# A change to a kernel

A Trainium2 kernel in raw Bass. Each change is traced through the code before it is run; then its result is given, and at the end why.

## The inputs

The reference program's inputs, by name, type and shape:

~~~text
x: float32 [32, 32, 512]
ctx_768: float32 [32, 257, 384]
mask_BxS_bk0: bool [32, 32]
L0_xattn_Wq: float32 [512, 512]
L0_xattn_Wkv: float32 [1024, 384]
L0_attn_Wq: float32 [512, 1024]
L0_attn_bq: float32 [1024]
L0_attn_Wk: float32 [512, 1024]
L0_attn_bk: float32 [1024]
L0_attn_Wv: float32 [512, 1024]
L0_attn_bv: float32 [1024]
L0_attn_Wb: float32 [512, 16]
L0_attn_bb: float32 [16]
L0_attn_Wfd: float32 [512, 16]
L0_attn_bfd: float32 [16]
L0_attn_fast_decay_bias: float32 [16]
L0_attn_Wsd: float32 [512, 16]
L0_attn_bsd: float32 [16]
L0_attn_slow_decay_bias: float32 [16]
L0_attn_Wfg: float32 [512, 16]
L0_attn_bfg: float32 [16]
L0_attn_Wsg: float32 [512, 16]
L0_attn_bsg: float32 [16]
L0_attn_Wg: float32 [512, 1024]
L0_attn_bg: float32 [1024]
L0_attn_onorm_w: float32 [64]
L0_attn_Wo: float32 [1024, 512]
L0_attn_bo: float32 [512]
L0_attn_resonance_flux: float32 []
L0_ffn_router_w: float32 [512, 8]
L0_ffn_gate_proj: float32 [8, 512, 1408]
L0_ffn_up_proj: float32 [8, 512, 1408]
L0_ffn_down_proj: float32 [8, 1408, 512]
~~~

## The kernel

This version passes the check below. Parts that the changes do not touch are left out, as marked.

~~~python
from contextlib import ExitStack, contextmanager
import concourse.bass as bass
from concourse import mybir
F32 = mybir.dt.float32
F32R = mybir.dt.float32r
U8 = mybir.dt.uint8
I32 = mybir.dt.int32
ALU = mybir.AluOpType
ACT = mybir.ActivationFunctionType
AX = mybir.AxisListType
P = 128
B, N, C = 32, 32, 512
TOK = B * N
NT = TOK // P
BT = P // N
KC = C // P
M, CY = 257, 384
KY = CY // P
HX, DX = 16, 32
HG = P // DX
H, DK = 16, 64
# ... lines 22 to 30 stand in the diff
RING = 4
NB = -(-F // BLK)
TILES = (2 * TOK + E * (P - 1)) // P
NG = 5
EPS = 1e-5
@contextmanager
def cleared_semaphores(nc):
    made = []
    def sem(name):
        made.append(nc.alloc_semaphore(name))
        return made[-1]
# ... lines 42 to 44 left out
class Chain:
    def __init__(self, eng, sem):
        self.eng, self.sem, self.n, self.base = eng, sem, 0, 0
    def link(self, ins):
        self.n += 1
        ins.then_inc(self.sem, 1)
        self.eng.wait_ge(self.sem, self.base + self.n)
def layer_norm(nc, tag, x_nat, xnT, ident, psum, row_scale=None, residual_T=None, before=None, after=None, xn=None):
    with ExitStack() as ctx:
        sb = lambda name, shape: ctx.enter_context(nc.sbuf_tensor(tag + name, shape, F32))
        sem = lambda name: ctx.enter_context(nc.semaphore(tag + name))
        stats, mv = sb("stats", [P, NT, 6]), sb("mv", [P, NT, 2])
        var, std, rs = sb("var", [P, NT]), sb("std", [P, NT]), sb("rs", [P, NT])
        xn = xn if xn is not None else sb("xn", [P, NT, C])
        own, added, res_ready, var_ready, std_ready = sem("own"), sem("added"), sem("res"), sem("varr"), sem("stdr")
        xn_ready, tr_done, copied = sem("xnr"), sem("tr"), sem("cp")
        b = before or {}
        with nc.Block() as block:
            @block.sync
            def _(sp):
# ... lines 65 to 67 left out
            def _(pool):
# ... lines 69 to 71 left out
            def _(dve):
                ch = Chain(dve, own)
                if "vector" in b:
                    b["vector"](dve, ch)
                for t in range(NT):
                    if residual_T is not None:
                        dve.wait_ge(res_ready, t + 1)
                        nc.vector.tensor_tensor(x_nat[:, t, :], x_nat[:, t, :], psum[2 + t % 2], ALU.add).then_inc(added, 1)
                        dve.wait_ge(added, t + 1)
                    ins = nc.vector.bn_stats(stats[:, t, :], x_nat[:, t, :])
                ch.link(ins)
                for t in range(NT):
                    ins = nc.vector.bn_aggr(mv[:, t, :], stats[:, t, :])
# ... lines 85 to 94 left out
            def _(act):
# ... lines 96 to 102 left out
            def _(pe):
# ... lines 104 to 123 left out
def cross_attention(nc, d, ps, ident, x_nat, xnT, mask_scale):
    with ExitStack() as ctx:
        sb = lambda name, shape: ctx.enter_context(nc.sbuf_tensor(name, shape, F32))
        sem = lambda name: ctx.enter_context(nc.semaphore(name))
# ... lines 128 to 171 left out
        with nc.Block() as block:
            @block.tensor
            def _(pe):
                for i in range(2 * KC):
                    c, hf = i % KC, i // KC
# ... lines 177 to 192 left out
        sb = lambda name, shape: ctx.enter_context(nc.sbuf_tensor(name, shape, F32))
        sem = ctx.enter_context(cleared_semaphores(nc))
# ... lines 195 to 208 left out
        t_done, t_copied, o_done, o_taken, qb_done = sem("t_done"), sem("t_copied"), sem("o_done"), sem("o_taken"), sem("qb_done")
# ... lines 210 to 348 left out
def project(nc, d, ps, ident, xnT, v_nat):
    with ExitStack() as ctx:
        sb = lambda name, shape: ctx.enter_context(nc.sbuf_tensor(name, shape, F32))
        sem = lambda name: ctx.enter_context(nc.semaphore(name))
# ... lines 353 to 364 left out
        zeroed, consts, bias_done = sem("g_zeroed"), sem("p_consts"), sem("g_bias_done")
        pj_done, pj_used, sq_done, qq_mm, qq_used = sem("pj_done"), sem("pj_used"), sem("sq_done"), sem("qq_mm"), sem("qq_used")
# ... lines 367 to 372 left out
        with nc.Block() as block:
            @block.sync
            def _(sp):
# ... lines 376 to 400 left out
            def _(pool):
# ... lines 402 to 410 left out
            def _(pe):
                for hf in range(2):
                    cols = slice(hf * HALF, (hf + 1) * HALF)
# ... lines 414 to 437 left out
                    for t in range(hf * TH, (hf + 1) * TH):
                        tc = tile_cols(t)
                        for j in range(PAIRS):
# ... lines 441 to 445 left out
                            if j < 4:
                                for i in range(2):
                                    for a in range(2):
                                        rows = slice(a * DK, (a + 1) * DK)
                                        mm = pe.matmul(bank[a][:, i * 2 * P:(i + 1) * 2 * P], kqT[rows, 2 * j + i, 0, tc],
                                                       kqT[rows, 2 * j + i, :, tc], start=True, stop=True)
                            elif j < 6:
                                for i in range(4):
                                    for a in range(2):
                                        rows, c = slice(a * DK, (a + 1) * DK), (j - 4) * 4 + i
# ... lines 456 to 461 left out
            def take_pair(eng, copy, a, t, j):
# ... lines 463 to 468 left out
                if j == 6:
                    copy(v_nat[:, t, a * 512:(a + 1) * 512], bank).then_inc(used, 1)
                    return
                for b in range(BT):
                    rows = slice(b * N, (b + 1) * N)
# ... lines 474 to 479 left out
                    ins = copy(dst, src)
                ins.then_inc(used, 1)
            @block.vector
            def _(dve):
                dve.wait_ge(w_in[3], 16 * (2 * NG + 2))
                nc.vector.tensor_tensor(g_bias[:, :], g_bias[:, :], g_bias2[:, :], ALU.add).then_inc(bias_done, 1)
                for hf in range(2):
                    for c in range(HC):
                        dve.wait_ge(pj_used, hf * JOBS + HC + c + 1)
                        if hf * HC + c >= 2:
                            dve.wait_ge(qq_mm, hf * HC + c - 1)
                        nc.vector.tensor_tensor(q_sq[c % 2][:, :], kqT[:, c, 1, :], kqT[:, c, 1, :], ALU.mult).then_inc(sq_done, 1)
                    dve.wait_ge(qq_mm, (hf + 1) * HC)
                    nc.vector.tensor_copy(qq[:, hf * HALF:(hf + 1) * HALF], ps[6][0:H, :]).then_inc(qq_used, 1)
                    for t in range(hf * TH, (hf + 1) * TH):
# ... lines 495 to 497 left out
            def _(act):
                for hf in range(2):
                    cols = slice(hf * HALF, (hf + 1) * HALF)
                    if hf:
                        act.wait_ge(pair_done, hf * TH * PAIRS)
                    n = hf * JOBS
                    for part in (0, 1, 3, 2):
                        for c in range(HC if part < 3 else 1):
                            act.wait_ge(pj_done, n + 1)
                            if part == 3:
                                act.wait_ge(bias_done, 1)
                                nc.scalar.activation(gates[:, cols], ps[PJ_BANK[n % 3]][0:NG * H, :], ACT.Sigmoid,
                                                     bias=g_bias[:, 0:1]).then_inc(pj_used, 1)
                            else:
                                dst = vT[:, c, :] if part == 2 else kqT[:, c, part, :]
                                nc.scalar.activation(dst, ps[PJ_BANK[n % 3]], ACT.Silu,
                                                     bias=bias[:, part, c:c + 1]).then_inc(pj_used, 1)
                            n += 1
# ... lines 516 to 555 stand in the diff
            return ap.to_broadcast([P] + shape)
        with nc.Block() as block:
            @block.sync
            def _(sp):
# ... lines 560 to 711 stand in the diff
        sem = lambda name: ctx.enter_context(nc.semaphore(name))
        wg, wo = sb("wg", [P, KC, H * DK]), sb("wo", [P, HC, C])
# ... lines 714 to 726 stand in the diff
        with nc.Block() as block:
            @block.sync
            def _(sp):
                sp.dma_start(wg[:, :, :], d["Wg"].rearrange("(k p) n -> p k n", p=P)).then_inc(w_in, 16)
                sp.dma_start(bg[:, :], d["bg"]).then_inc(w_in, 16)
                sp.dma_start(wo[:, :, :], d["Wo"].rearrange("(c p) n -> p c n", p=P)).then_inc(w_in, 16)
                for a in range(2):
                    sp.dma_start(w_norm[a * DK:(a + 1) * DK, :], d["onorm_w"]).then_inc(w_in, 16)
                sp.dma_start(bo[:, :], d["bo"].to_broadcast([P, C])).then_inc(w_in, 16)
                for t in range(NT):
                    s = t % 2
                    if t >= 2:
# ... lines 739 to 750 stand in the diff
                nc.gpsimd.memset(eps[:, :], EPS).then_inc(consts, 1)
                pool.wait_ge(consts, 2)
                for a in range(2):
                    nc.gpsimd.memset(same_head[a * DK:(a + 1) * DK, a * DK:(a + 1) * DK], 1.0).then_inc(consts, 1)
            @block.tensor
            def _(pe):
                pe.wait_ge(w_in, 96)
                for n in range(2 * HC):
                    c, hf = n % HC, n // HC
                    if n >= 4:
                        pe.wait_ge(g_used, n - 3)
                    for k in range(KC):
                        mm = pe.matmul(ps[n % 4], wg[:, k, c * P:(c + 1) * P], xnT[:, k, hf * HALF:(hf + 1) * HALF],
                                       start=(k == 0), stop=(k == KC - 1))
                    mm.then_inc(g_done, 1)
                pe.wait_ge(g_used, 2 * HC)
# ... lines 767 to 793 stand in the diff
                        pe.matmul(ps[i], same_head[:, :], o_sq[:, 4 * i:4 * i + 4, :].rearrange("p c n -> p (c n)"),
                                  start=True, stop=True).then_inc(ss_done, 1)
                    pe.wait_ge(normed, t + 1)
                    for c in range(HC):
                        mm = pe.matmul(ps[2], o_g[:, c, :], wo[:, c, :], start=(c == 0), stop=(c == HC - 1))
                    mm.then_inc(y_done, 1)
            @block.scalar
            def _(act):
                act.wait_ge(w_in, 96)
                for n in range(2 * HC):
                    c, hf = n % HC, n // HC
                    act.wait_ge(g_done, n + 1)
# ... lines 806 to 814 stand in the diff
                    for a in range(2):
                        for i in range(2):
                            rows = slice(a * DK, (a + 1) * DK)
                            nc.scalar.activation(o_sq[rows, 4 * i:4 * i + 4, :].rearrange("p c n -> p (c n)"),
                                                 ps[4 + 2 * a + i][rows, :], ACT.Square).then_inc(o_squared, 1)
                    for i in range(2):
# ... lines 821 to 823 left out
                        nc.scalar.activation(o_rms[:, 4 * i:4 * i + 4, :].rearrange("p c n -> p (c n)"), ps[i], ACT.Sqrt,
                                             scale=1.0 / DK, bias=eps[:, 0:1]).then_inc(rms_done, 1)
            @block.vector
            def _(dve):
                dve.wait_ge(w_in, 96)
                dve.wait_ge(g_used, 2 * HC)
                for t in range(NT):
                    nc.vector.tensor_tensor(x_nat[:, t, :], x_nat[:, t, :], bo[:, :], ALU.add).then_inc(x_bias, 1)
                    dve.wait_ge(o_done, t + 1)
                    if t:
                        dve.wait_ge(y_done, t)
                    for a in range(2):
                        for i in range(2):
                            rows = slice(a * DK, (a + 1) * DK)
                            dve.wait_ge(o_squared, 4 * t + 2 * a + i + 1)
                            nc.vector.tensor_tensor(o_g[rows, 4 * i:4 * i + 4, :],
                                                    ps[4 + 2 * a + i][rows, :].rearrange("p (c n) -> p c n", c=4),
                                                    gT[rows, 4 * i:4 * i + 4, t * P:(t + 1) * P], ALU.mult).then_inc(o_gated, 1)
# ... lines 842 to 844 left out
                    dve.wait_ge(o_gated, 4 * (t + 1))
                    nc.vector.scalar_tensor_tensor(o_g[:, :, :], o_rms[:, :, :], w_norm[:, 0:1], o_g[:, :, :],
                                                   ALU.mult, ALU.mult).then_inc(normed, 1)
# ... lines 848 to 862 stand in the diff
        sb = lambda name, shape: ctx.enter_context(nc.sbuf_tensor(name, shape, F32))
        sem = lambda name: ctx.enter_context(nc.semaphore(name))
        router = sb("router", [P, KC, E])
        order = sb("order", [P, E])
        before_m, ones_m = sb("before_m", [P, P]), sb("ones_m", [P, P])
        lower8, steps, tile_no = sb("lower8", [P, E, E]), sb("steps", [P, NT]), sb("tile_no", [P, TILES])
# ... lines 869 to 872 left out
        spread, earlier, count = sb("spread", [P, NT, E, NT]), sb("earlier", [P, NT, E]), sb("count", [P, E])
        over, tiles, cube, start = sb("over", [P, E, NT]), sb("tiles", [P, E]), sb("cube", [P, E, E]), sb("start", [P, E])
        pos, picked = sb("pos", [P, NT, E]), sb("picked", [P, NT, E])
        slot_f, seen, which = sb("slot_f", [P, 2, NT]), sb("seen", [P, TILES, E - 1]), sb("which", [P, TILES])
        changed = sb("changed", [P, TILES])
        w_in, consts, scored, own, shifted, exp_done = sem("rt_in"), sem("rt_consts"), sem("scored"), sem("rt_own"), sem("shifted"), sem("rt_exp")
        counted, ranked, slots_ready, scattered = sem("counted"), sem("ranked"), sem("slots_ready"), sem("scattered")
        wide = lambda ap: ap[:, :, None].to_broadcast([P, NT, E])
        N_CONSTS = 4 + E + NT + (E - 1) + TILES
        with nc.Block() as block:
            @block.sync
            def _(sp):
                sp.dma_start(router[:, :, :], d["router_w"].rearrange("(k p) e -> p k e", p=P)).then_inc(w_in, 16)
            @block.gpsimd
            def _(pool):
# ... lines 888 to 902 left out
                for r in range(2):
                    for t in range(NT):
                        nc.gpsimd.indirect_dma_start(
                            out=d["x_slots"], out_offset=bass.IndirectOffsetOnAxis(ap=slot[:, r * NT + t:r * NT + t + 1], axis=0),
                            in_=xn3[:, t, :], in_offset=None).then_inc(scattered, 16)
                pool.wait_ge(scattered, 16 * 2 * NT)
            @block.tensor
            def _(pe):
# ... lines 911 to 921 left out
            def _(act):
# ... lines 923 to 925 left out
            def _(dve):
                link = Chain(dve, own).link
                tt, red = nc.vector.tensor_tensor, nc.vector.tensor_reduce
# ... lines 929 to 974 left out
def experts(nc, d, ps, ident, x_nat, slot, slot_w, tile_expert, out):
    with ExitStack() as ctx:
        sb = lambda name, shape, dt=F32: ctx.enter_context(nc.sbuf_tensor(name, shape, dt))
        sem = lambda name: ctx.enter_context(nc.semaphore(name))
# ... lines 979 to 994 left out
        summed, stored = sem("summed"), sem("stored")
# ... lines 996 to 999 left out
        with nc.Block() as block:
            @block.sync
            def _(sp):
# ... lines 1003 to 1090 left out
            def _(act):
# ... lines 1092 to 1145 left out
            def _(pool):
# ... lines 1147 to 1163 left out
            def _(dve):
                def split_x(s):
                    dve.wait_ge(xh_done, s + 1)
                    nc.vector.tensor_tensor(xl[s % 2][:, :, :].rearrange("p k n -> p (k n)"), ps[X_BANK],
                                            xh[s % 2][:, :, :].rearrange("p k n -> p (k n)").bitcast(F32),
                                            ALU.subtract).then_inc(xl_done, 1)
                def split_gate_up(n):
# ... lines 1171 to 1174 left out
                    nc.vector.tensor_tensor(gl[n % RING][:, :, :, 0:bw].rearrange("p k a f -> p (k a) f"),
                                            w_gu[:, :, :, b * BLK:b * BLK + bw].rearrange("p k a f -> p (k a) f"),
                                            gh[n % RING][:, :, :, 0:bw].rearrange("p k a f -> p (k a) f").bitcast(F32),
                                            ALU.subtract).then_inc(gl_done, 1)
# ... lines 1179 to 1181 left out
                for n in range(STEPS + 1):
# ... lines 1183 to 1191 left out
                    if n:
# ... lines 1193 to 1197 left out
                        nc.vector.tensor_tensor(hl[m % 2][:, 0:bw // P, :].rearrange("p c n -> p (c n)"),
                                                ps[H_BANK + m % 2][:, 0:bw],
                                                hh[m % 2][:, 0:bw // P, :].rearrange("p c n -> p (c n)").bitcast(F32),
                                                ALU.subtract).then_inc(hl_done, 1)
                    if n % NB == 2 and n // NB + 1 < TILES:
                        split_x(n // NB + 1)
                for t in range(NT):
                    dve.wait_ge(y_in[t], 32)
                    for r in range(2):
                        nc.vector.scalar_tensor_tensor(x_nat[:, t, :], yg[r][t][:, :], slot_w[:, r, t:t + 1], x_nat[:, t, :],
                                                       ALU.mult, ALU.add).then_inc(summed, 1)
                        dve.wait_ge(summed, 2 * t + r + 1)
def perceiver_layer(nc, d, out):
    with ExitStack() as ctx:
        sb = lambda name, shape, dt=F32: ctx.enter_context(nc.sbuf_tensor(name, shape, dt))
        ps = [ctx.enter_context(nc.psum_tensor(f"bank{i}", [P, 512], F32))[:, :] for i in range(8)]
        ident = sb("ident", [P, P])
        x_nat = sb("x_nat", [P, NT, C])
        mask_scale = sb("mask_scale", [P, NT])
        weight = sb("weight", [P, NT, E])
# ... lines 1218 to 1227 stand in the diff
    import concourse.bacc as bacc
    from concourse.bass_utils import run_bass_kernel_spmd as run
    a = {k: np.asarray(v) for k, v in inputs.items()}
    lay = np.ascontiguousarray
    arrays = {
        "x": lay(a["x"].reshape(TOK, C)),
# ... lines 1234 to 1241 left out
    for name in ("bq", "bk", "bv", "bg"):
        arrays[name] = lay(a["L0_attn_" + name].reshape(HC, P).T)
    for name in ("bb", "bfd", "bsd", "bfg", "bsg", "fast_decay_bias", "slow_decay_bias", "onorm_w"):
        arrays[name] = lay(a["L0_attn_" + name].reshape(-1, 1))
    arrays["bo"] = lay(a["L0_attn_bo"].reshape(1, C))
# ... lines 1247 to 1250 left out
    d = {k: nc.dram_tensor("in_" + k, v.shape, mybir.dt.from_np(v.dtype), kind="ExternalInput").ap()
         for k, v in arrays.items()}
    for name, shape in SCRATCH.items():
# ... lines 1254 to 1258 left out
~~~

## The check

Each version is built for the chip and then run in the instruction-level simulator with its race detector on. The run must end, and the outputs must be finite and agree with the reference within bounds. A version can fail by a data race, a semaphore race, a deadlock, NaN or inf, wrong values, a read of memory that it has not written, or a refusal by the build. The simulator fills memory that was never written with NaN and refuses most reads of bytes that still belong to an earlier tile.

## Change 1, to the kernel above

~~~diff
--- before.py
+++ after.py
@@ -22,9 +22,13 @@
 HC = H * DK // P
 HALF = TOK // 2
 TH = HALF // P
-BH = B // 2
-SG = BH * H // P
+SG = B * H // P
 BS = P // H
+W = 8
+NZ = 10
+PSI = 8
+PROD = 2 * SG * sum(W * min(x + W, N - 1) for x in range(0, N, W))
+CAP_SCALE = 1.0 / DK ** 2
 E, F = 8, 1408
 FC = F // P
 BLK = 256
@@ -516,40 +520,34 @@
                     for t in range(hf * TH, (hf + 1) * TH):
                         for j in range(PAIRS):
                             take_pair(act, nc.scalar.copy, 1, t, j)
-def recurrence(nc, d, hf):
+def recurrence(nc, d):
     with ExitStack() as ctx:
-        sb = lambda name, shape: ctx.enter_context(nc.sbuf_tensor(f"{name}_{hf}", shape, F32))
-        sem = lambda name: ctx.enter_context(nc.semaphore(f"{name}_{hf}"))
+        sb = lambda name, shape: ctx.enter_context(nc.sbuf_tensor(name, shape, F32))
+        sem = lambda name: ctx.enter_context(nc.semaphore(name))
         G = sb("r_gram", [P, SG, N, 3, N])
         gt = sb("r_gates", [P, SG, NG + 1, N])
-        kk = sb("r_kk", [P, SG, N, N, 2])
-        coef = sb("r_coef", [P, SG, N, 2 * N])
-        outw = sb("r_outw", [P, SG, 2 * N, N])
-        prod = sb("r_prod", [P, 2 * SG, N, 2 * N])
+        bk = sb("r_bk", [P, SG, N, N])
+        outw = sb("r_outw", [P, SG, N, N])
+        prod, q_prod = sb("r_prod", [P, PROD]), sb("r_qprod", [P, SG * N * N // 4])
         rkq, inv = sb("r_rkq", [P, SG, 2, N]), sb("r_inv", [P, SG, 2, N])
-        neg_beta = sb("r_nbeta", [P, SG, N])
-        cf = sb("r_cf", [P, SG, N, 9])
-        kap, tmp = sb("r_kap", [P, SG, N]), sb("r_tmp", [P, SG, N])
+        bk2, rho, kap, tmp = sb("r_bk2", [P, SG, N]), sb("r_rho", [P, SG, N]), sb("r_kap", [P, SG, N]), sb("r_tmp", [P, SG, N])
+        cf = prod[:, 0:SG * N * NZ].rearrange("p (s t k) -> p s t k", s=SG, t=N)
+        mix, wz = sb("r_mix", [P, 3, NZ]), sb("r_wz", [P, SG, N, 3, NZ])
         rf = sb("r_rf", [P, 1])
-        blank = sb("r_blank", [P, C]) if hf == 0 else None
-        mix = sb("r_mix", [P, 3, 9])
-        wz = sb("r_wz", [P, SG, N, 3, 9])
-        z = sb("r_z", [P, SG, 9])
-        phi = sb("r_phi", [P, SG, 2, 2 * N])
-        psi = [sb(f"r_psi{i}", [P, SG, 2, 2 * N]) for i in range(2)]
-        y = sb("r_y", [P, SG, 2, 2 * N])
-        pred = sb("r_pred", [P, 2 * SG, N])
-        vp = sb("r_vp", [P, 2 * SG, N])
-        dots = sb("r_dots", [P, SG, 3, N])
-        zz, n2 = sb("r_zz", [P, SG, 3, 9]), sb("r_n2", [P, SG, 3])
-        nm, root, c2 = sb("r_nm", [P, SG, 2]), sb("r_root", [P, SG, 2]), sb("r_c2", [P, SG, 3])
-        cap = [sb(f"r_cap{i}", [P, SG, 2]) for i in range(2)]
-        cd = sb("r_cd", [P, SG, 2])
-        cg, outs, outsum = sb("r_cg", [P, SG, 2]), sb("r_outs", [P, SG, 2, 2 * N]), sb("r_outsum", [P, SG, 2 * N])
-        loaded, own, pool_own, sq_ready, sq_done, nm_ready, root_ready = (
-            sem("r_loaded"), sem("r_own"), sem("r_pool"), sem("r_sqr"), sem("r_sqd"), sem("r_nmr"), sem("r_rootr"))
-        psi_ready, out_done, stored, zeroed, coef_ready = sem("r_psir"), sem("r_outd"), sem("r_stored"), sem("r_zeroed"), sem("r_coefr")
-        blanked, blank_out = sem("r_blanked"), sem("r_blank_out")
+        half_low = sb("r_half_low", [P, W, W])
+        blank = outw[:, 0, 0:C // N, :].rearrange("p j t -> p (j t)")
+        z, zz, n2 = sb("r_z", [P, NZ, SG]), sb("r_zz", [P, SG, 3, NZ]), sb("r_n2", [P, 3, SG])
+        phi, pr, vp = sb("r_phi", [P, 2, SG, N]), sb("r_pr", [P, 2, SG, N]), sb("r_vp", [P, 2, SG, N])
+        dots = sb("r_dots", [P, 2, 2, SG, N])
+        psi = [sb(f"r_psi{i}", [P, 2, SG, N]) for i in range(PSI)]
+        cap = [sb(f"r_cap{i}", [P, 2, SG]) for i in range(PSI)]
+        nm, root = sb("r_nm", [P, 2, SG]), sb("r_root", [P, 2, SG])
+        cd, cdd = sb("r_cd", [P, 2, SG]), sb("r_cdd", [P, 3, SG])
+        cg, outs, outsum = sb("r_cg", [P, 2, SG]), sb("r_outs", [P, 2, SG, N]), sb("r_outsum", [P, SG, N])
+        loaded, own, zeroed, masked, sq_ready, sq_done = (sem("r_loaded"), sem("r_own"), sem("r_zeroed"), sem("r_masked"),
+                                                          sem("r_sqr"), sem("r_sqd"))
+        bk_ready, q_own, psi_ready, out_done, stored = sem("r_bkr"), sem("r_qown"), sem("r_psir"), sem("r_outd"), sem("r_stored")
+        nm_ready, root_ready, blank_out = sem("r_nmr"), sem("r_rootr"), sem("r_blank_out")
         LOADS = 2 * SG * BS + 1
         POOL_STEPS = 4
         def bc(ap, shape):
@@ -560,152 +558,168 @@
                 sp.dma_start(rf[:, :], d["rf"].to_broadcast([P, 1])).then_inc(loaded, 16)
                 for s in range(SG):
                     for i in range(BS):
-                        b = (hf * SG + s) * BS + i
+                        b = s * BS + i
                         rows = slice(i * H, (i + 1) * H)
                         sp.dma_start(G[rows, s, :, :, :].rearrange("h i e n -> h i (e n)"),
                                      d["gram"][b * N:(b + 1) * N, :].rearrange("i (h e) -> h i e", h=H)).then_inc(loaded, 16)
                         sp.dma_start(gt[rows, s, :, :],
                                      d["gates"].rearrange("(g h) t -> h g t", h=H)[:, :, b * N:(b + 1) * N]).then_inc(loaded, 16)
-                if hf == 0:
-                    sp.wait_ge(blanked, 1)
-                    sp.dma_start(d["x_slots"].rearrange("(s p) c -> p s c", p=P),
-                                 blank[:, None, :].to_broadcast([P, TILES, C])).then_inc(blank_out, 16)
-                    sp.wait_ge(blank_out, 16)
-                sp.wait_ge(coef_ready, 1)
+                sp.wait_ge(zeroed, 3)
+                sp.dma_start(d["x_slots"].rearrange("(s p) c -> p s c", p=P),
+                             blank[:, None, :].to_broadcast([P, TILES, C])).then_inc(blank_out, 16)
+                sp.wait_ge(blank_out, 16)
                 sp.wait_ge(out_done, N * POOL_STEPS)
                 for s in range(SG):
-                    seq = slice((hf * SG + s) * P, (hf * SG + s + 1) * P)
-                    sp.dma_start(d["coef"][seq, :], coef[:, s, :, :].rearrange("p j m -> p (j m)")).then_inc(stored, 16)
-                    sp.dma_start(d["outw"][seq, :], outw[:, s, :, :].rearrange("p m t -> p (m t)")).then_inc(stored, 16)
-                sp.wait_ge(stored, 32 * SG)
+                    sp.dma_start(d["outw"][s * P:(s + 1) * P, :], outw[:, s, :, :].rearrange("p j t -> p (j t)")).then_inc(stored, 16)
+                sp.wait_ge(stored, 16 * SG)
             @block.gpsimd
             def _(pool):
-                nc.gpsimd.memset(coef[:, :, :, :], 0.0).then_inc(zeroed, 1)
+                nc.gpsimd.memset(half_low[:, :, :], 0.0).then_inc(masked, 1)
+                nc.gpsimd.memset(z[:, 0:NZ - 1, :], 0.0).then_inc(zeroed, 1)
+                nc.gpsimd.memset(z[:, NZ - 1:NZ, :], 1.0).then_inc(zeroed, 1)
+                pool.wait_ge(masked, 1)
+                for x in range(W):
+                    if x:
+                        nc.gpsimd.memset(half_low[:, x, 0:x], 1.0).then_inc(masked, 1)
+                    nc.gpsimd.memset(half_low[:, x, x:x + 1], 0.5).then_inc(masked, 1)
                 nc.gpsimd.memset(outw[:, :, :, :], 0.0).then_inc(zeroed, 1)
-                nc.gpsimd.memset(z[:, :, 0:8], 0.0).then_inc(zeroed, 1)
-                nc.gpsimd.memset(z[:, :, 8:9], 1.0).then_inc(zeroed, 1)
-                nc.gpsimd.memset(phi[:, :, :, :], 0.0).then_inc(zeroed, 1)
-                if hf == 0:
-                    nc.gpsimd.memset(blank[:, :], 0.0).then_inc(blanked, 1)
-                pool.wait_ge(zeroed, 5)
-                nc.gpsimd.memset(phi[:, :, 0, 0:2 * N:2], 1.0).then_inc(zeroed, 1)
-                nc.gpsimd.memset(phi[:, :, 1, 1:2 * N:2], 1.0).then_inc(zeroed, 1)
+                q_link = Chain(pool, q_own).link
+                pool.wait_ge(loaded, 16 * LOADS)
+                pool.wait_ge(bk_ready, 1)
+                for i in range(N - 1, 0, -1):
+                    n = N - i
+                    part = q_prod[:, 0:SG * i * n].rearrange("p (s j t) -> p s j t", s=SG, j=i)
+                    q_link(nc.gpsimd.tensor_tensor(part, bc(bk[:, :, i, 0:i][:, :, :, None], [SG, i, n]),
+                                                   bc(G[:, :, i, 1, i:N][:, :, None, :], [SG, i, n]), ALU.mult))
+                    q_link(nc.gpsimd.tensor_tensor(G[:, :, 0:i, 1, i:N], G[:, :, 0:i, 1, i:N], part, ALU.subtract))
+                pool.wait_ge(zeroed, 3)
+                pool.wait_ge(blank_out, 16)
                 for t in range(N):
-                    m = 2 * (t + 1)
+                    u, m, n = t % PSI, t + 1, t * POOL_STEPS
                     pool.wait_ge(psi_ready, t + 1)
-                    n = t * POOL_STEPS
-                    nc.gpsimd.tensor_tensor(cg[:, :, :], cap[t % 2][:, :, :], gt[:, :, 3:5, t], ALU.mult).then_inc(out_done, 1)
+                    nc.gpsimd.tensor_tensor(cg[:, :, :], cap[u][:, :, :], gt[:, :, 3:5, t].rearrange("p s e -> p e s"),
+                                            ALU.mult).then_inc(out_done, 1)
                     pool.wait_ge(out_done, n + 1)
-                    nc.gpsimd.tensor_tensor(outs[:, :, :, 0:m], psi[t % 2][:, :, :, 0:m], bc(cg[:, :, :, None], [SG, 2, m]),
+                    nc.gpsimd.tensor_tensor(outs[:, :, :, 0:m], psi[u][:, :, :, 0:m], bc(cg[:, :, :, None], [2, SG, m]),
                                             ALU.mult).then_inc(out_done, 1)
                     pool.wait_ge(out_done, n + 2)
-                    nc.gpsimd.tensor_tensor(outsum[:, :, 0:m], outs[:, :, 0, 0:m], outs[:, :, 1, 0:m], ALU.add).then_inc(out_done, 1)
+                    nc.gpsimd.tensor_tensor(outsum[:, :, 0:m], outs[:, 0, :, 0:m], outs[:, 1, :, 0:m], ALU.add).then_inc(out_done, 1)
                     pool.wait_ge(out_done, n + 3)
-                    nc.gpsimd.tensor_tensor(outw[:, :, 0:m, t].rearrange("p s (i k) -> p s i k", k=2),
-                                            outsum[:, :, 0:m].rearrange("p s (i k) -> p s i k", k=2),
-                                            bc(G[:, :, 0:t + 1, 1, t][:, :, :, None], [SG, t + 1, 2]), ALU.mult).then_inc(out_done, 1)
+                    nc.gpsimd.tensor_tensor(outw[:, :, 0:m, t], outsum[:, :, 0:m], G[:, :, 0:m, 1, t], ALU.mult).then_inc(out_done, 1)
             @block.scalar
             def _(act):
                 act.wait_ge(sq_ready, 1)
                 nc.scalar.activation(inv[:, :, :, :], rkq[:, :, :, :], ACT.Sqrt).then_inc(sq_done, 1)
                 for t in range(N):
                     act.wait_ge(nm_ready, t + 1)
-                    nc.scalar.activation(root[:, :, :], nm[:, :, :], ACT.Sqrt, scale=1.0 / DK ** 2).then_inc(root_ready, 1)
+                    nc.scalar.activation(root[:, :, :], nm[:, :, :], ACT.Sqrt).then_inc(root_ready, 1)
             @block.vector
             def _(dve):
-                ch = Chain(dve, own)
-                link = ch.link
+                link = Chain(dve, own).link
                 tt, ts, red = nc.vector.tensor_tensor, nc.vector.tensor_scalar, nc.vector.tensor_reduce
+                stt = nc.vector.scalar_tensor_tensor
                 Gf = G[:, :, :, :, :].rearrange("p s i e n -> p s (i e n)")
                 diag = lambda e: Gf[:, :, e * N:e * N + (N - 1) * (3 * N + 1) + 1:3 * N + 1]
+                beta, rk, rq = gt[:, :, 0, :], rkq[:, :, 0, :], rkq[:, :, 1, :]
                 dve.wait_ge(loaded, 16 * LOADS)
-                dve.wait_ge(zeroed, 7)
                 ts(rkq[:, :, 0, :], diag(0), 1e-6, None, ALU.add)
                 ts(rkq[:, :, 1, :], gt[:, :, NG, :], 1e-6, None, ALU.add).then_inc(sq_ready, 1)
                 rf1 = rf[:, 0:1]
-                ts(mix[:, 0, 2:3], rf1, 0.0, 1.0, ALU.mult, ALU.add)
-                ts(mix[:, 2, 4:5], rf1, 0.0, 1.0, ALU.mult, ALU.add)
-                ts(mix[:, 0, 3:4], rf1, 2.0, None, ALU.mult)
-                ts(mix[:, 2, 3:4], rf1, 2.0, None, ALU.mult)
-                ts(mix[:, 1, 2:3], rf1, 1.0, None, ALU.mult)
-                ts(mix[:, 1, 4:5], rf1, 1.0, None, ALU.mult)
-                tt(mix[:, 0, 4:5], rf1, rf1, ALU.mult)
-                tt(mix[:, 2, 2:3], rf1, rf1, ALU.mult)
-                link(ts(mix[:, 1, 3:4], rf1, rf1, 1.0, ALU.mult, ALU.add))
-                nc.vector.tensor_copy(mix[:, :, 5:8], mix[:, :, 2:5])
-                red(mix[:, :, 8:9], mix[:, :, 2:5], AX.X, ALU.add)
-                nc.vector.scalar_tensor_tensor(mix[:, :, 0], mix[:, :, 2], 2.0, mix[:, :, 3], ALU.mult, ALU.add)
-                link(nc.vector.scalar_tensor_tensor(mix[:, :, 1], mix[:, :, 4], 2.0, mix[:, :, 3], ALU.mult, ALU.add))
+                ts(mix[:, 0, 6:7], rf1, 0.0, 1.0, ALU.mult, ALU.add)
+                ts(mix[:, 2, 8:9], rf1, 0.0, 1.0, ALU.mult, ALU.add)
+                ts(mix[:, 0, 7:8], rf1, 2.0, None, ALU.mult)
+                ts(mix[:, 2, 7:8], rf1, 2.0, None, ALU.mult)
+                ts(mix[:, 1, 6:7], rf1, 1.0, None, ALU.mult)
+                ts(mix[:, 1, 8:9], rf1, 1.0, None, ALU.mult)
+                tt(mix[:, 0, 8:9], rf1, rf1, ALU.mult)
+                tt(mix[:, 2, 6:7], rf1, rf1, ALU.mult)
+                link(ts(mix[:, 1, 7:8], rf1, rf1, 1.0, ALU.mult, ALU.add))
+                red(mix[:, :, 9:10], mix[:, :, 6:9], AX.X, ALU.add)
+                ts(mix[:, :, 2:6:3], mix[:, :, 6:9:2], 2.0, None, ALU.mult)
+                nc.vector.tensor_copy(mix[:, :, 3], mix[:, :, 7])
+                nc.vector.tensor_copy(mix[:, :, 4], mix[:, :, 7])
+                link(stt(mix[:, :, 0], mix[:, :, 6], 2.0, mix[:, :, 7], ALU.mult, ALU.add))
+                link(stt(mix[:, :, 1], mix[:, :, 8], 2.0, mix[:, :, 7], ALU.mult, ALU.add))
+                ts(mix[:, :, 0:6], mix[:, :, 0:6], CAP_SCALE, None, ALU.mult)
+                link(ts(mix[:, :, 9:10], mix[:, :, 9:10], CAP_SCALE, None, ALU.mult))
                 dve.wait_ge(sq_done, 1)
                 link(nc.vector.reciprocal(rkq[:, :, :, :], inv[:, :, :, :]))
+                link(tt(rho[:, :, :], beta, rk, ALU.mult))
+                link(tt(bk2[:, :, :], rho[:, :, :], rk, ALU.mult))
+                for x in range(0, N, W):
+                    ins = tt(bk[:, :, x:x + W, 0:x + W], G[:, :, x:x + W, 0, 0:x + W], bc(bk2[:, :, x:x + W, None], [SG, W, x + W]), ALU.mult)
+                ins.then_inc(bk_ready, 1)
+                link(tt(kap[:, :, :], bk2[:, :, :], beta, ALU.mult))
+                link(tt(kap[:, :, :], kap[:, :, :], diag(0), ALU.mult))
+                tt(cf[:, :, :, 9], kap[:, :, :], diag(2), ALU.mult)
+                link(tt(tmp[:, :, :], beta, kap[:, :, :], ALU.subtract))
+                for x in range(2):
+                    link(tt(cf[:, :, :, x], tmp[:, :, :], rk, ALU.mult))
+                link(stt(tmp[:, :, :], beta, -2.0, kap[:, :, :], ALU.mult, ALU.add))
+                link(tt(tmp[:, :, :], tmp[:, :, :], rk, ALU.mult))
+                link(tt(tmp[:, :, :], tmp[:, :, :], rk, ALU.mult))
+                nc.vector.tensor_copy(cf[:, :, :, 2:6], bc(tmp[:, :, :, None], [SG, N, 4]))
+                for x in range(6, 9):
+                    ts(cf[:, :, :, x], beta, 0.0, 1.0, ALU.mult, ALU.add)
+                for x in range(2):
+                    nc.vector.tensor_copy(phi[:, x, :, :], rho[:, :, :])
+                    link(tt(gt[:, :, 3 + x, :], gt[:, :, 3 + x, :], rq, ALU.mult))
+                dve.wait_ge(masked, 2 * W)
+                for x in range(0, N, W):
+                    vv = G[:, :, x:x + W, 2, x:x + W]
+                    tt(vv, vv, bc(half_low[:, None, :, :], [SG, W, W]), ALU.mult)
                 for s in range(SG):
-                    kkq = G[:, s, :, 0:2, :]
-                    link(tt(kkq, kkq, bc(rkq[:, s, None, :, :], [N, 2, N]), ALU.mult))
-                    link(tt(kkq.rearrange("p i e n -> p i (e n)"), kkq.rearrange("p i e n -> p i (e n)"),
-                            bc(rkq[:, s, 0, :, None], [N, 2 * N]), ALU.mult))
-                    tt_last = nc.vector.tensor_copy(kk[:, s, :, :, :], bc(G[:, s, :, 0, :][:, :, :, None], [N, N, 2]))
-                beta = gt[:, :, 0, :]
-                link(tt(kap[:, :, :], beta, beta, ALU.mult))
-                link(tt(kap[:, :, :], kap[:, :, :], diag(0), ALU.mult))
-                ts(neg_beta[:, :, :], beta, -1.0, None, ALU.mult)
-                tt(cf[:, :, :, 0], beta, kap[:, :, :], ALU.subtract)
-                tt(cf[:, :, :, 1], beta, kap[:, :, :], ALU.subtract)
-                for i in range(2, 5):
-                    for s in range(SG):
-                        nc.vector.scalar_tensor_tensor(cf[:, s, :, i], beta[:, s, :], -2.0, kap[:, s, :], ALU.mult, ALU.add)
-                fd, sd = gt[:, :, 1, :], gt[:, :, 2, :]
-                tt(cf[:, :, :, 5], fd, fd, ALU.mult)
-                tt(cf[:, :, :, 6], fd, sd, ALU.mult)
-                tt(cf[:, :, :, 7], sd, sd, ALU.mult)
-                link(tt(cf[:, :, :, 8], kap[:, :, :], diag(2), ALU.mult))
-                for s in range(SG):
-                    ins = tt(wz[:, s, :, :, :], bc(cf[:, s, :, None, :], [N, 3, 9]), bc(mix[:, None, :, :], [N, 3, 9]), ALU.mult)
+                    ins = tt(wz[:, s, :, :, :], bc(cf[:, s, :, None, :], [N, 3, NZ]), bc(mix[:, None, :, :], [N, 3, NZ]), ALU.mult)
                 link(ins)
+                dve.wait_ge(bk_ready, 1)
+                for i in range(N - 2, 0, -1):
+                    n = N - 1 - i
+                    part = prod[:, 0:SG * i * n].rearrange("p (s j t) -> p s j t", s=SG, j=i)
+                    link(tt(part, bc(bk[:, :, i, 0:i][:, :, :, None], [SG, i, n]),
+                            bc(G[:, :, i, 0, i + 1:N][:, :, None, :], [SG, i, n]), ALU.mult))
+                    link(tt(G[:, :, 0:i, 0, i + 1:N], G[:, :, 0:i, 0, i + 1:N], part, ALU.subtract))
+                dve.wait_ge(zeroed, 2)
                 for t in range(N):
-                    m = 2 * t
+                    u, m = t % PSI, t + 1
                     if t:
-                        link(tt(y[:, :, :, 0:m], phi[:, :, :, 0:m],
-                                bc(kk[:, :, t, 0:t, :].rearrange("p s i k -> p s (i k)")[:, :, None, :], [SG, 2, m]), ALU.mult))
-                        for st in range(2):
-                            ins = tt(prod[:, st::2, 0:t, 0:m], coef[:, :, 0:t, 0:m],
-                                     bc(y[:, :, st, None, 0:m], [SG, t, m]), ALU.mult)
+                        link(tt(pr[:, :, :, 0:t], phi[:, :, :, 0:t], bc(G[:, None, :, 0:t, 0, t], [2, SG, t]), ALU.mult))
+                        rows = [(x, min(x + W, m), min(x + W, t)) for x in range(0, m, W)]
+                        parts, at = [], 0
+                        for lo, hi, cols in rows:
+                            size = 2 * SG * (hi - lo) * cols
+                            parts.append(prod[:, at:at + size].rearrange("p (a s i j) -> p a s i j", a=2, s=SG, i=hi - lo))
+                            at += size
+                        for (lo, hi, cols), part in zip(rows, parts):
+                            for a in range(2):
+                                ins = tt(part[:, a], G[:, :, lo:hi, 2, 0:cols],
+                                         bc(pr[:, a, :, None, 0:cols], [SG, hi - lo, cols]), ALU.mult)
                         link(ins)
-                        link(red(pred[:, :, 0:t], prod[:, :, 0:t, 0:m], AX.X, ALU.add))
-                        for st in range(2):
-                            ins = tt(prod[:, st::2, 0:t + 1, 0:t], G[:, :, 0:t + 1, 2, 0:t],
-                                     bc(pred[:, st::2, None, 0:t], [SG, t + 1, t]), ALU.mult)
-                        link(tt(coef[:, :, 0:t, m:m + 2].rearrange("p s j k -> p s k j"),
-                                pred[:, :, 0:t].rearrange("p (s k) j -> p s k j", k=2),
-                                bc(neg_beta[:, :, t][:, :, None, None], [SG, 2, t]), ALU.mult))
-                        link(red(vp[:, :, 0:t + 1], prod[:, :, 0:t + 1, 0:t], AX.X, ALU.add))
-                    ins = nc.vector.tensor_copy(coef[:, :, t, m:m + 2], bc(beta[:, :, t][:, :, None], [SG, 2]))
-                    if t == N - 1:
-                        ins.then_inc(coef_ready, 1)
-                    if t:
-                        nc.vector.tensor_copy(z[:, :, 0:2], vp[:, :, t].rearrange("p (s k) -> p s k", k=2))
-                        vpv = vp[:, :, 0:t].rearrange("p (s k) j -> p s k j", k=2)
-                        tt(dots[:, :, 0:2, 0:t], vpv, bc(pred[:, 0::2, None, 0:t], [SG, 2, t]), ALU.mult)
-                        link(tt(dots[:, :, 2, 0:t], vp[:, 1::2, 0:t], pred[:, 1::2, 0:t], ALU.mult))
-                        link(red(z[:, :, 2:5], dots[:, :, :, 0:t], AX.X, ALU.add))
-                    link(tt(zz[:, :, :, :], wz[:, :, t, :, :], bc(z[:, :, None, :], [SG, 3, 9]), ALU.mult))
-                    link(red(n2[:, :, :], zz[:, :, :, :], AX.X, ALU.add))
-                    ts(nm[:, :, :], n2[:, :, 0:3:2], 0.0, None, ALU.max).then_inc(nm_ready, 1)
-                    if t >= 2:
-                        dve.wait_ge(out_done, (t - 1) * POOL_STEPS)
-                    u = t % 2
-                    w = m + 2
-                    nc.vector.scalar_tensor_tensor(psi[u][:, :, 0, 0:w], phi[:, :, 1, 0:w], rf1, phi[:, :, 0, 0:w], ALU.mult, ALU.add)
-                    nc.vector.scalar_tensor_tensor(psi[u][:, :, 1, 0:w], phi[:, :, 0, 0:w], rf1, phi[:, :, 1, 0:w], ALU.mult, ALU.add)
+                        for (lo, hi, cols), part in zip(rows, parts):
+                            ins = red(vp[:, :, :, lo:hi].rearrange("p a s i -> p (a s) i"),
+                                      part.rearrange("p a s i j -> p (a s) i j"), AX.X, ALU.add)
+                        link(ins)
+                        nc.vector.tensor_copy(z[:, 0:2, :], vp[:, :, :, t])
+                        for a in range(2):
+                            ins = tt(dots[:, a, :, :, 0:t], vp[:, :, :, 0:t], bc(pr[:, a, None, :, 0:t], [2, SG, t]), ALU.mult)
+                        link(ins)
+                        link(red(z[:, 2:6, :], dots[:, :, :, :, 0:t].rearrange("p a b s t -> p (a b) s t"), AX.X, ALU.add))
+                    link(tt(zz[:, :, :, :], wz[:, :, t, :, :], bc(z[:, :, :].rearrange("p k s -> p s k")[:, :, None, :], [SG, 3, NZ]), ALU.mult))
+                    link(red(n2[:, :, :].rearrange("p r s -> p s r"), zz[:, :, :, :], AX.X, ALU.add))
+                    if t >= PSI:
+                        dve.wait_ge(out_done, (t - PSI + 1) * POOL_STEPS)
+                    ts(nm[:, :, :], n2[:, 0:3:2, :], 0.0, None, ALU.max).then_inc(nm_ready, 1)
+                    stt(psi[u][:, 0, :, 0:m], phi[:, 1, :, 0:m], rf1, phi[:, 0, :, 0:m], ALU.mult, ALU.add)
+                    stt(psi[u][:, 1, :, 0:m], phi[:, 0, :, 0:m], rf1, phi[:, 1, :, 0:m], ALU.mult, ALU.add)
                     dve.wait_ge(root_ready, t + 1)
                     link(ts(root[:, :, :], root[:, :, :], 1.0, None, ALU.max))
                     nc.vector.reciprocal(cap[u][:, :, :], root[:, :, :]).then_inc(psi_ready, 1)
                     dve.wait_ge(psi_ready, t + 1)
                     if t < N - 1:
-                        tt(c2[:, :, 0:2], cap[u][:, :, :], bc(cap[u][:, :, 0:1], [SG, 2]), ALU.mult)
-                        tt(c2[:, :, 2:3], cap[u][:, :, 1:2], cap[u][:, :, 1:2], ALU.mult)
-                        link(tt(cd[:, :, :], cap[u][:, :, :], gt[:, :, 1:3, t + 1], ALU.mult))
-                        tt(z[:, :, 5:8], n2[:, :, :], c2[:, :, :], ALU.mult)
-                        link(tt(phi[:, :, :, 0:w], psi[u][:, :, :, 0:w], bc(cd[:, :, :, None], [SG, 2, w]), ALU.mult))
+                        link(tt(cd[:, :, :], cap[u][:, :, :], gt[:, :, 1:3, t + 1].rearrange("p s e -> p e s"), ALU.mult))
+                        tt(cdd[:, 0:2, :], cd[:, :, :], bc(cd[:, 0:1, :], [2, SG]), ALU.mult)
+                        link(tt(cdd[:, 2:3, :], cd[:, 1:2, :], cd[:, 1:2, :], ALU.mult))
+                        tt(z[:, 6:9, :], n2[:, :, :], cdd[:, :, :], ALU.mult)
+                        link(tt(phi[:, :, :, 0:m], psi[u][:, :, :, 0:m], bc(cd[:, :, :, None], [2, SG, m]), ALU.mult))
 def outputs(nc, d, ps, x_nat, xnT, v_nat):
     with ExitStack() as ctx:
         sb = lambda name, shape: ctx.enter_context(nc.sbuf_tensor(name, shape, F32))
@@ -714,13 +728,11 @@
         bg, w_norm, bo, eps = sb("bg", [P, HC]), sb("w_norm", [P, 1]), sb("bo", [P, C]), sb("o_eps", [P, 1])
         same_head = sb("same_head", [P, P])
         gT = sb("gT", [P, HC, TOK])
-        coef = [sb(f"o_coef{s}", [P, H, 2 * N]) for s in range(2)]
-        outw = [sb(f"o_outw{s}", [P, BT, HC, N]) for s in range(2)]
-        u = sb("o_u", [P, BT, 512])
+        outw = [sb(f"o_outw{s}", [P, H, N]) for s in range(2)]
         o_sq, o_g, o_rms = sb("o_sq", [P, HC, P]), sb("o_g", [P, HC, P]), sb("o_rms", [P, HC, P])
         w_in, t_in = sem("ow_in"), [sem(f"ot_in{s}") for s in range(2)]
         consts, g_done, g_used = sem("o_consts"), sem("g_done"), sem("g_used")
-        u_done, u_copied, o_done, o_squared, o_gated = sem("u_done"), sem("u_copied"), sem("oo_done"), sem("o_squared"), sem("o_gated")
+        o_done, o_squared, o_gated = sem("oo_done"), sem("o_squared"), sem("o_gated")
         ss_done, rms_done, inv_done, normed, y_done, y_used = (sem("ss_done"), sem("rms_done"), sem("oinv_done"), sem("normed"),
                                                                sem("y_done"), sem("y_used"))
         x_bias = sem("x_bias")
@@ -739,12 +751,8 @@
                         sp.wait_ge(o_done, t - 1)
                     for i in range(BT):
                         b = t * BT + i
-                        sp.dma_start(coef[s][i * N:(i + 1) * N, :, :],
-                                     d["coef"][b * H:(b + 1) * H, :].rearrange("h (j m) -> j h m", j=N)).then_inc(t_in[s], 16)
-                        for a in range(2):
-                            sp.dma_start(outw[s][a * DK:(a + 1) * DK, i, :, :],
-                                         d["outw"][b * H:(b + 1) * H, :].rearrange("(c a) (m t) -> a m c t", a=2, t=N)[a]
-                                         ).then_inc(t_in[s], 16)
+                        sp.dma_start(outw[s][i * N:(i + 1) * N, :, :],
+                                     d["outw"][b * H:(b + 1) * H, :].rearrange("h (j t) -> j h t", j=N)).then_inc(t_in[s], 16)
             @block.gpsimd
             def _(pool):
                 nc.gpsimd.memset(same_head[:, :], 0.0).then_inc(consts, 1)
@@ -767,27 +775,18 @@
                 pe.wait_ge(consts, 4)
                 for t in range(NT):
                     s = t % 2
-                    pe.wait_ge(t_in[s], 16 * 3 * BT * (t // 2 + 1))
+                    pe.wait_ge(t_in[s], 16 * BT * (t // 2 + 1))
                     if t:
                         pe.wait_ge(y_used, t)
-                    for h in range(H):
-                        for i in range(BT):
-                            rows = slice(i * N, (i + 1) * N)
-                            a, c = h % 2, h // 2
-                            mm = pe.matmul(ps[i][a * DK:(a + 1) * DK, c * DK:(c + 1) * DK], coef[s][rows, h, :],
-                                           v_nat[rows, t, h * DK:(h + 1) * DK], start=True, stop=True)
-                    mm.then_inc(u_done, 1)
-                    pe.wait_ge(u_copied, BT * (t + 1))
-                    if t:
                         pe.wait_ge(o_gated, 4 * t)
                         pe.wait_ge(o_squared, 4 * t)
                     for i in range(BT):
-                        for c in range(HC):
-                            for a in range(2):
-                                rows = slice(a * DK, (a + 1) * DK)
-                                col = (c % 4) * P + i * N
-                                mm = pe.matmul(ps[4 + 2 * a + c // 4][rows, col:col + N], u[rows, i, c * DK:(c + 1) * DK],
-                                               outw[s][rows, i, c, :], start=True, stop=True)
+                        rows = slice(i * N, (i + 1) * N)
+                        for h in range(H):
+                            a, c = h % 2, h // 2
+                            col = (c % 4) * P + i * N
+                            mm = pe.matmul(ps[4 + 2 * a + c // 4][a * DK:(a + 1) * DK, col:col + N],
+                                           v_nat[rows, t, h * DK:(h + 1) * DK], outw[s][rows, h, :], start=True, stop=True)
                     mm.then_inc(o_done, 1)
                     pe.wait_ge(o_squared, 4 * (t + 1))
                     for i in range(2):
@@ -806,9 +805,6 @@
                     nc.scalar.activation(gT[:, c, hf * HALF:(hf + 1) * HALF], ps[n % 4], ACT.Silu, bias=bg[:, c:c + 1]).then_inc(g_used, 1)
                 act.wait_ge(consts, 4)
                 for t in range(NT):
-                    act.wait_ge(u_done, t + 1)
-                    for i in range(BT):
-                        nc.scalar.copy(u[:, i, :], ps[i]).then_inc(u_copied, 1)
                     act.wait_ge(o_done, t + 1)
                     if t:
                         act.wait_ge(ss_done, 2 * t)
@@ -848,15 +844,13 @@
                     dve.wait_ge(y_done, t + 1)
                     dve.wait_ge(x_bias, t + 1)
                     nc.vector.tensor_tensor(x_nat[:, t, :], x_nat[:, t, :], ps[2], ALU.add).then_inc(y_used, 1)
-def delta_rule(nc, d, ps, ident, x_nat, xnT, xn3):
+def delta_rule(nc, d, ps, ident, x_nat, xnT):
     with nc.sbuf_tensor("v_nat", [P, NT, H * DK], F32) as v_nat:
         project(nc, d, ps, ident, xnT, v_nat)
-        for hf in range(2):
-            recurrence(nc, d, hf)
+        recurrence(nc, d)
         outputs(nc, d, ps, x_nat, xnT, v_nat)
-    layer_norm(nc, "n3_", x_nat, xnT, ident, ps, xn=xn3)
 SCRATCH = {"v_last": (B, C), "gram": (TOK, H * 3 * N), "gates": ((NG + 1) * H, TOK),
-           "coef": (B * H, N * 2 * N), "outw": (B * H, 2 * N * N),
+           "outw": (B * H, N * N),
            "x_slots": (TILES * P, C), "y_slots": (TILES * P, C)}
 def route(nc, d, ps, xnT, xn3, weight, slot, slot_w, tile_expert):
     with ExitStack() as ctx:
@@ -1218,10 +1212,12 @@
         slot = sb("slot", [P, 2 * NT], I32)
         slot_w = sb("slot_w", [P, 2, NT])
         tile_expert = sb("tile_expert", [P, 2, TILES], I32)
-        with nc.sbuf_tensor("xnT", [P, KC, TOK], F32) as xnT, nc.sbuf_tensor("xn3", [P, NT, C], F32) as xn3:
+        with nc.sbuf_tensor("xnT", [P, KC, TOK], F32) as xnT:
             cross_attention(nc, d, ps, ident, x_nat, xnT, mask_scale)
-            delta_rule(nc, d, ps, ident, x_nat, xnT, xn3)
-            route(nc, d, ps, xnT, xn3, weight, slot, slot_w, tile_expert)
+            delta_rule(nc, d, ps, ident, x_nat, xnT)
+            with nc.sbuf_tensor("xn3", [P, NT, C], F32) as xn3:
+                layer_norm(nc, "n3_", x_nat, xnT, ident, ps, xn=xn3)
+                route(nc, d, ps, xnT, xn3, weight, slot, slot_w, tile_expert)
         experts(nc, d, ps, ident, x_nat, slot, slot_w, tile_expert, out)
 def kernel(**inputs):
     import numpy as np
~~~

### Trace

1. The hunks in order.
 - Constants: SG becomes 32*16/128 = 4; W=8, NZ=10, PSI=8, PROD and CAP_SCALE are new.
 - `recurrence`: one call, no `coef` or `kk`. New are `bk`, flat `prod` and `q_prod`, `half_low`, `cf` aliased in `prod`, `blank` aliased in `outw`, eight `psi`/`cap` slots, and new semaphores.
 - sync: 64 gate and gram loads, the blank DMA, stores of `outw` only.
 - gpsimd: mask memsets, Q elimination, output steps.
 - scalar: Sqrt loses its scale.
 - vector: new coefficients, K elimination, blockwise V product.
 - `outputs`: the `u` stage goes; v_nat is multiplied by `outw` straight into banks 4 to 7; `t_in` counts change.
 - `layer_norm` for n3 and `xn3` move after `delta_rule`.

2. Space in `recurrence`, bytes per partition. G 49152, gt 3072, bk 16384, outw 16384 make 84992. PROD = 8*8*(8+16+24+31) = 5056 elements, 20224 bytes: 105216. q_prod 4096, rkq and inv 2048, four vectors 2048: 113408. mix 120, wz 15360, rf 4, half_low 256, z/zz/n2 688: 129836. phi/pr/vp 3072, dots 2048, psi 8192, cap 256: 143404. nm/root 64, cd/cdd 80, cg/outs/outsum 1568: 145116. Outside: v_nat 32768, xnT 16384, x_nat 16384, ident 512, mask_scale 32, weight 256, slot 64, slot_w 64, tile_expert 184 (TILES = 23), in all 66648. The total is 211764. The Trainium skill's SBUF page leaves about 208 KiB. The margin is about 1,100 bytes; rounding the odd sizes to 32 bytes takes under 100. It fits narrowly.

3. Do the flat scratches hold their parts? At t=31, rows are (0,8,8), (8,16,16), (16,24,24), (24,32,31), giving 8*632 = 5056, exactly PROD. K elimination peaks at 4*15*16 = 960; Q at 4*16*16 = 1024, exactly q_prod. `cf` needs 1280. Its last reads are the `wz` products, and `link(ins)` stands before the first `part` write into `prod`. Closed.

4. Masks and zeros. `masked` gets 1 for the whole memset, then 8 diagonal and 7 row memsets: 16 = `2 * W`. `pool.wait_ge(masked, 1)` orders the overwrites. `zeroed` gets z, z's last column, then outw: 3. DVE waits for 2. Could the outw increment stand in for a z increment? All three come from one strict FIFO queue and outw is after both, so that order supports 2 meaning both z memsets. The blank DMA reads `outw[:, 0, 0:16, :]`, 16*32 = 512 = C zeros, after `zeroed` 3; Pool writes outw only after `pool.wait_ge(blank_out, 16)`. Closed.

5. G is edited by two engines. DVE writes plane 0 and the diagonal blocks of plane 2; Pool writes plane 1. `bk` reads plane 0 before the K elimination, signals `bk_ready`, and DVE waits for it too. Of G, Pool reads only plane 1; it also reads `bk`, and it first waits `loaded` 16*65 (LOADS = 2*4*8+1, matching the DMAs). DVE never reads plane 1. The byte sets are disjoint. `diag(0)` and `diag(2)` are read before the masking, with links between; `bk` columns 0:i lie inside the written 0:x+W. Closed.

6. Is the elimination right? For t>i, `G[j,0,t] -= bk[i,j]*G[i,0,t]` with i descending applies (I - beta k k^T) for i=t-1 first, then down to j+1, and G[i,t] has already taken the larger i. `bk` keeps original products. For Q, i=t is included (`i:N`), as the output at t follows the update at t. Both states share that operator, so phi per column suffices: it starts at rho = beta*rk, and columns beyond m stay untouched until reached. rk of the reader is in cf and rq in the gates. Consistent.

7. The norm. With L the lower triangle and half diagonal, the full form is 2L for 00 and 11, while 01 plus 10 gives one full cross form. `ts(mix[:, :, 2:6:3], mix[:, :, 6:9:2], 2.0, ...)` doubles columns 2 and 5; columns 3 and 4 copy column 7. `dots` merged `(a b)` gives 00, 01, 10, 11 in z[2:6]. z[0:2] is vp row t over columns below t, with mask 1. Terms 0 to 5 and 9 take CAP_SCALE; 6 to 8 do not, as n2 is already scaled. Decays move from cf into cdd = cd0², cd0cd1, cd1², built with t+1 at step t. Dropping the Sqrt scale agrees.
 Trip t=8: rows (0,8,8) and (8,9,8); row 8 reads columns 0 to 7. Correct. Trip t=0 has z zeros and a final one.

8. Same-engine hazards on DVE. The skill's vector page warns that a read after write needs a semaphore. mix column 7 is linked before its reads; tmp is linked at each rewrite; the cf copies and the phi copies precede `link(tt(gt...))`. In the loop pr, products, vp, dots, z, zz, n2, root and cd each reach a link before use. nm is followed by an ACT wait; the psi writes precede the reciprocal whose `psi_ready` is awaited. The z[6:9] write is followed by the phi link. Closed.

9. Ring of eight. At t=8 DVE waits `out_done` 4, Pool's trip 0 complete; at t=31, 96, trip 23 complete. Slot u is t-8's. Pool trip t needs `psi_ready` t+1, given without any wait on that trip. Pool's early Q phase depends on DVE's `bk_ready`, which needs no Pool output. sp's blank DMA needs `zeroed` 3, reached before Pool's first wait on DVE. Final `out_done` 128 = N*4. No cycle.

10. Operand shapes. Every tensor_tensor has at most three free dimensions: [SG,i,n], [2,SG,t], [SG,W,W], [N,3,NZ]. `vp` and `part` merge (a s) over adjacent strides. Pool operands are all SBUF. Legal on these lines.

11. `outputs`. DRAM row s*128+i*16+h equals b*16+h, as the reader takes it. `outw[s][rows, h, :]` is K=32 by N=32 and v_nat K=32 by M=64 at the same partitions; the product is [dk, t]. `t_in` has BT DMAs per visit: 64*(t//2+1). Slot reuse waits `o_done` t-1.

12. Are there PE bank conflicts? Rows i*32 are four row tiles, and all write banks 4 to 7, whereas the removed stage used bank i per tile. The skill warns that different row tiles must not write one bank at once. With i outermost, h=0..7 uses banks 4 and 6 and h=8..15 uses 5 and 7. Bank 4 is last used by tile i at h=6, bank 6 at h=7, and tile i+1 starts bank 4 at h=0: nine matmuls stand between. MATMULs complete in program order, so overlap would need ten in flight; no semaphore bars it, and it remains a small doubt. Every matmul has start=True on its own columns, so no partial sum is lost.

13. Removed waits in `outputs`. ss(t) reuses banks 0 and 1: `normed` of t-1, awaited before y(t-1), follows o_rms. Bank 2 is covered by `y_used`; banks 4 to 7 by `o_gated` and `o_squared` 4t. At t=0 `g_used` 16 stands. `xn3` is written by `layer_norm` in the same scope before `route` reads it.

14. No certain fault was found. The riskiest new access is Pool writing `outw` over the bytes of `blank`, closed by `pool.wait_ge(blank_out, 16)`. The residual doubts are the row tiles sharing banks 4 to 7 and the narrow space margin. The forecast is a pass.

Verdict before the run: it passes the check (chance of passing: 80 in 100).

### Result

The version failed with a data race.

~~~text
PsumBankConflict: PSUM bank conflict (core 0): PE WRITE(bank4) and the earlier PE WRITE(bank4) both use PSUM bank 4, partitions 0-31, and nothing orders them: the earlier instruction is PE instruction #2210 and engine PE is only synchronized with PE instructions through #2203. PSUM collision: two Tensor Engine matmuls from different row tiles (stationary operands at SBUF partitions 0 and 32, tiling mode 32x64) write the same PSUM bank quadrant (partitions 0-63 and 0-63) without ordering. The PE array runs different row tiles of one tiling mode concurrently; on trn2 this is NRT error 1004 (PSUM_COLLISION) at 4 or more fp32 columns per matmul and silently wrong sums at 1-2 columns.
Prior Instruction I-4853 :  PE Matmult out=[dt.float32@bank4_set+384:[[512, 64], [1, 32]]] in=[dt.float32@o_outw0_set+192:[[512, 32], [1, 32]], dt.float32@v_nat_set+384:[[8192, 32], [1, 64]]] start_tensor_calc=True stop_tensor_calc=True tile_size=(32, 64) tile_position=(0, 0) 
Current Instruction I-4863 :  PE Matmult out=[dt.float32@bank4_set+32:[[512, 64], [1, 32]]] in=[dt.float32@o_outw0_set+16384:[[512, 32], [1, 32]], dt.float32@v_nat_set+262144:[[8192, 32], [1, 64]]] start_tensor_calc=True stop_tensor_calc=True tile_size=(32, 64) tile_position=(32, 0) 
~~~

## Trying a fix

Step 12 found it: at t=0, I-4853 is i=0, h=6 (bank4+384, stationary partition 0) and I-4863 is i=1, h=0 (bank4+32, partition 32). Program order is insufficient; each row tile needs its own bank.

~~~diff
--- before.py
+++ after.py
@@ -785,6 +785,5 @@
                         for h in range(H):
                             a, c = h % 2, h // 2
-                            col = (c % 4) * P + i * N
-                            mm = pe.matmul(ps[4 + 2 * a + c // 4][a * DK:(a + 1) * DK, col:col + N],
+                            mm = pe.matmul(ps[4 + i][a * DK:(a + 1) * DK, c * N:(c + 1) * N],
                                            v_nat[rows, t, h * DK:(h + 1) * DK], outw[s][rows, h, :], start=True, stop=True)
                     mm.then_inc(o_done, 1)
@@ -809,9 +808,8 @@
                     if t:
                         act.wait_ge(ss_done, 2 * t)
-                    for a in range(2):
-                        for i in range(2):
-                            rows = slice(a * DK, (a + 1) * DK)
-                            nc.scalar.activation(o_sq[rows, 4 * i:4 * i + 4, :].rearrange("p c n -> p (c n)"),
-                                                 ps[4 + 2 * a + i][rows, :], ACT.Square).then_inc(o_squared, 1)
+                    for i in range(BT):
+                        nc.scalar.activation(o_sq[:, :, i * N:(i + 1) * N],
+                                             ps[4 + i][:, 0:HC * N].rearrange("p (c n) -> p c n", c=HC),
+                                             ACT.Square).then_inc(o_squared, 1)
                     for i in range(2):
                         act.wait_ge(ss_done, 2 * t + i + 1)
@@ -829,11 +827,9 @@
                     if t:
                         dve.wait_ge(y_done, t)
-                    for a in range(2):
-                        for i in range(2):
-                            rows = slice(a * DK, (a + 1) * DK)
-                            dve.wait_ge(o_squared, 4 * t + 2 * a + i + 1)
-                            nc.vector.tensor_tensor(o_g[rows, 4 * i:4 * i + 4, :],
-                                                    ps[4 + 2 * a + i][rows, :].rearrange("p (c n) -> p c n", c=4),
-                                                    gT[rows, 4 * i:4 * i + 4, t * P:(t + 1) * P], ALU.mult).then_inc(o_gated, 1)
+                    for i in range(BT):
+                        dve.wait_ge(o_squared, 4 * t + i + 1)
+                        nc.vector.tensor_tensor(o_g[:, :, i * N:(i + 1) * N],
+                                                ps[4 + i][:, 0:HC * N].rearrange("p (c n) -> p c n", c=HC),
+                                                gT[:, :, t * P + i * N:t * P + (i + 1) * N], ALU.mult).then_inc(o_gated, 1)
                     dve.wait_ge(rms_done, 2 * (t + 1))
                     nc.vector.reciprocal(o_rms[:, :, :], o_rms[:, :, :]).then_inc(inv_done, 1)
~~~

Row tile `i` now writes only bank 4+i, 256 columns, its two column tiles on disjoint partitions. Both readers take the same layout, and `o_squared` and `o_gated` still rise by four per trip, so every wait keeps its meaning. No space is added. New risks are the strided three-dimensional operands and wrong values from the recurrence, which the stopped run never compared. The bank layout itself looks sound, so a pass is likely. Chance of passing: 85 in 100.

The patched version passed the check.

The run confirms that one bank per row tile clears the conflict and that the values agree; it was not run on a chip. The patch cures the fault without a new wait and keeps the removed `u` stage out. "each row tile needs its own bank" is too strict: a semaphore wait between the row tiles that share a bank would also order their writes. The printed `outputs` shows no other place to mend.

## Why change 1 failed

The rule stands in the message and in the Trainium skill's PSUM page: different row tiles may not write one bank at once, and software must synchronise them. Disjoint columns do not help.

The previous kernel's `u` stage sent row tile `i` to `ps[i]`, and its second stage sent row tiles 0 and 64 to banks 4/5 and 6/7.

The run does not show whether a pair with nine matmuls between it would still overlap on a chip.

The trace in hindsight. Step 12 found the fault and then discounted it: "no semaphore bars it, and it remains a small doubt." In-order completion does not prevent row tiles from running concurrently, and the rule it cited asks for synchronisation by software. The printed loop has no wait between i=0 and i=1, while the removed stages gave each row tile banks of its own; that contrast decided it before the run. Its "ten in flight" is also off: nine between the pair make eleven with both ends.

Step 13 closed banks 4 to 7 with `o_gated` and `o_squared` at 4t. Those waits cover reuse from tile t-1 only, never the writes inside one t; the patched version still relies on them for that reuse, and separates the writes inside one t by bank. Step 14 then ranked an unordered bank pair as residual, although it occurs at every t.

The space sum of step 2 recounts to 211764 bytes and stands.

To carry over. When a change slices the contraction rows of TensorE matmuls into row tiles, list the PSUM bank that each row tile writes; two row tiles of one tiling mode on one bank and quadrant need a wait or an explicit drain between them, or a bank each, whatever their columns or their distance in the queue.
